# A change to a kernel

A Trainium2 kernel in Tile for eight cores. Each change is traced through the code before it is run; then its result is given, and at the end why.

## The inputs

From the reference program:

~~~python
kernel_name = 'mk_flamingo_gated_d2_seqx_r4_9aa6df'
~~~

The reference program's inputs, by name, type and shape, before any split over the cores:

~~~text
x: bfloat16 [8, 256, 512]
ctx_512: bfloat16 [8, 256, 128]
g_xattn: bfloat16 [2]
g_ffn: bfloat16 [2]
L0_ffn_router_w: bfloat16 [512, 8]
L0_ffn_router_b: bfloat16 [8]
L0_ffn_expert_w: bfloat16 [8, 512, 512]
L0_ffn_expert_b: bfloat16 [8, 512]
L0_ffn_out_w: bfloat16 [512, 512]
L0_ffn_out_b: bfloat16 [512]
L1_xattn_Wq: bfloat16 [512, 512]
L1_xattn_Wkv_expand: bfloat16 [1024, 128]
L1_xattn_Wout: bfloat16 [512, 512]
L1_ffn_w_gate_up: bfloat16 [4096, 512]
L1_ffn_w_down: bfloat16 [512, 2048]
~~~

## The kernel

This version passes the check below.

~~~python
import contextlib
import concourse.bass as bass
import concourse.tile as tile
from concourse import mybir
from concourse.masks import make_identity
BF = mybir.dt.bfloat16
F32 = mybir.dt.float32
I32 = mybir.dt.int32
AF = mybir.ActivationFunctionType
ALU = mybir.AluOpType
AX = mybir.AxisListType
ET = mybir.EngineType
EPS = 1e-5
LIMIT = 70.0
SC0 = 0.25
SC1 = 1.0 / (32.0 ** 0.5)
def input_shard_spec():
    ax = ("core_a", "core_b", "hbm")
    return {"x": (ax, None, None), "ctx_512": (ax, None, None)}
def kernel(tc, ins, outs):
    nc = tc.nc
    out = outs[0]
    es = contextlib.ExitStack()
    with es:
        const = es.enter_context(tc.sbuf_pool(name="const", bufs=1))
        wts = es.enter_context(tc.sbuf_pool(name="wts", bufs=1))
        act = es.enter_context(tc.sbuf_pool(name="act", bufs=1))
        work = es.enter_context(tc.sbuf_pool(name="work", bufs=3))
        psS = es.enter_context(tc.psum_pool(name="psS", bufs=2))
        psM = es.enter_context(tc.psum_pool(name="psM", bufs=2))
        psT = es.enter_context(tc.psum_pool(name="psT", bufs=1))
        cur = [0]
        def bank(name, shape, dt=F32):
            return psT.tile(shape, dt, name=name, tag=f"T{cur[0]}")
        x_sb = act.tile([128, 2, 512], BF, name="x_sb")
        ctx_sb = act.tile([128, 2, 128], BF, name="ctx_sb")
        gts = const.tile([128, 4], BF, name="gts")
        nc.sync.dma_start(out=x_sb[:, 0, :], in_=ins["x"][0, 0:128, :])
        nc.scalar.dma_start(out=ctx_sb[:], in_=ins["ctx_512"][0].rearrange("(t p) c -> p t c", p=128))
        nc.sync.dma_start(out=x_sb[:, 1, :], in_=ins["x"][0, 128:256, :])
        nc.scalar.dma_start(out=gts[:, 0:2], in_=ins["g_xattn"][:].partition_broadcast(128))
        nc.sync.dma_start(out=gts[:, 2:4], in_=ins["g_ffn"][:].partition_broadcast(128))
        ctxT = act.tile([128, 1, 256], BF, name="ctxT")
        nc.sync.dma_start_transpose(out=ctxT[:], in_=ins["ctx_512"][0])
        wkvT = wts.tile([128, 1, 1024], BF, name="wkvT")
        nc.sync.dma_start_transpose(out=wkvT[:], in_=ins["L1_xattn_Wkv_expand"][:, :])
        eb_raw = wts.tile([32, 128], BF, name="eb_raw")
        nc.sync.dma_start(out=eb_raw[:], in_=ins["L0_ffn_expert_b"][:, :].rearrange("e (m p) -> (e m) p", p=128))
        rw = wts.tile([128, 4, 8], BF, name="rw")
        nc.sync.dma_start(out=rw[:], in_=ins["L0_ffn_router_w"][:, :].rearrange("(k p) e -> p k e", p=128))
        rb = wts.tile([1, 8], BF, name="rb")
        nc.sync.dma_start(out=rb[:], in_=ins["L0_ffn_router_b"][:].unsqueeze(0))
        ob = wts.tile([1, 512], BF, name="ob")
        nc.sync.dma_start(out=ob[:], in_=ins["L0_ffn_out_b"][:].unsqueeze(0))
        ew = [wts.tile([128, 4, 512], BF, name=f"ew{e}") for e in range(8)]
        for e in range(8):
            nc.sync.dma_start(out=ew[e][:], in_=ins["L0_ffn_expert_w"][e].rearrange("(k p) d -> p k d", p=128))
        ow = wts.tile([128, 4, 512], BF, name="ow")
        nc.sync.dma_start(out=ow[:], in_=ins["L0_ffn_out_w"][:, :].rearrange("(k p) d -> p k d", p=128))
        wqT = wts.tile([128, 4, 512], BF, name="wqT")
        nc.sync.dma_start_transpose(out=wqT[:], in_=ins["L1_xattn_Wq"][:, :])
        woT = wts.tile([128, 4, 512], BF, name="woT")
        nc.sync.dma_start_transpose(out=woT[:], in_=ins["L1_xattn_Wout"][:, :])
        guT = [wts.tile([128, 4, 1024], BF, name=f"guT{c}") for c in range(4)]
        wdT = [wts.tile([128, 8, 512], BF, name=f"wdT{c}") for c in range(2)]
        for c in (0, 2, 1, 3):
            nc.sync.dma_start_transpose(out=guT[c][:], in_=ins["L1_ffn_w_gate_up"][c * 1024:(c + 1) * 1024, :])
        for c in range(2):
            nc.sync.dma_start_transpose(out=wdT[c][:], in_=ins["L1_ffn_w_down"][:, c * 1024:(c + 1) * 1024])
        es.enter_context(tc.manual_schedule(engines={ET.PE, ET.Activation}))
        sched = contextlib.ExitStack()
        es.enter_context(sched)
        sched.enter_context(tc.manual_schedule(engines={ET.DVE, ET.Pool}))
        mhalf = const.tile([128, 1], F32, name="mhalf")
        nc.gpsimd.memset(mhalf[:], -0.5)
        ident = const.tile([128, 128], BF, name="ident")
        make_identity(nc, ident[:])
        ones1 = const.tile([1, 128], BF, name="ones1")
        nc.gpsimd.memset(ones1[:], 1.0)
        V0 = act.tile([128, 2, 8, 32], BF, name="V0")
        nc.gpsimd.memset(V0[:].rearrange("p a b c -> p (a b c)").bitcast(F32), 0.0)
        nc.gpsimd.memset(V0[:, :, :, 16:17], 1.0)
        V1 = act.tile([128, 2, 16, 33], BF, name="V1")
        nc.gpsimd.memset(V1[:, :, :, 32:33], 1.0)
        wz = const.tile([128, 512], BF, name="wz")
        nc.vector.memset(wz[:].bitcast(F32), 0.0)
        kpad = act.tile([128, 2, 2, 4, 32], BF, name="kpad")
        nc.vector.memset(kpad[:].rearrange("p a b c d -> p (a b c d)").bitcast(F32), 0.0)
        qpad = [act.tile([128, 2, 4, 4, 32], BF, name=f"qpad{t}") for t in range(2)]
        for t in range(2):
            nc.vector.memset(qpad[t][:].rearrange("p a b c d -> p (a b c d)").bitcast(F32), 0.0)
        gt32 = const.tile([128, 4], F32, name="gt32")
        tg_x = [gt32[:, 0:1], gt32[:, 1:2]]
        tg_f = [gt32[:, 2:3], gt32[:, 3:4]]
        tg_fh = const.tile([128, 1], F32, name="tg_fh")
        junk = const.tile([128, 1], F32, name="junk")
        nc.scalar.activation(out=junk[:], in_=mhalf[:], func=AF.Exp)
        warm = psS.tile([128, 512], F32, name="warm", tag="S")
        for i in range(8):
            nc.tensor.matmul(warm[:], lhsT=wz[:, 0:128], rhs=wz[:], start=True, stop=True)
        def rsqrt_var(mv, exact):
            rs = work.tile([128, 1], F32, name="rs", tag="rs")
            nc.vector.tensor_scalar(out=rs[:], in0=mv[:, 1:2], scalar1=EPS, scalar2=None, op0=ALU.add)
            if exact:
                nc.scalar.activation(out=rs[:], in_=rs[:], func=AF.Sqrt)
                nc.vector.reciprocal(out=rs[:], in_=rs[:])
            else:
                nc.gpsimd.tensor_tensor(out=rs[:], in0=rs[:], in1=mhalf[:], op=ALU.pow)
            return rs
        def aggr(st):
            mv = work.tile([128, 2], F32, name="mv", tag="mv")
            nc.vector.bn_aggr(out=mv[:], in_=st)
            return mv
        stat = [act.tile([128, 2], BF, name=f"stat{t}") for t in range(2)]
        statk = act.tile([128, 2, 2], BF, name="statk")
        KT = act.tile([128, 2, 256], BF, name="KT")
        QT = [act.tile([128, 2, 4, 128], BF, name=f"QT{t}") for t in range(2)]
        def q0_norm(t, mv, rs):
            xv = x_sb[:, t, :].rearrange("p (h r j d) -> p h j r d", h=2, r=4, j=4)
            for h in range(2):
                nc.vector.tensor_scalar(out=qpad[t][:, h, :, :, 0:16], in0=xv[:, h], scalar1=mv[:, 0:1], scalar2=rs[:],
                                        op0=ALU.subtract, op1=ALU.mult)
        def q0_T(t, h, eng):
            pq = bank("pq", [128, 4, 128], BF)
            for j in range(4):
                nc.tensor.transpose(pq[:, j, :], qpad[t][:, h, j].rearrange("p r d -> p (r d)"), ident[:])
            if eng == "act":
                nc.scalar.copy(out=QT[t][:, h], in_=pq[:])
            else:
                nc.vector.tensor_copy(out=QT[t][:, h], in_=pq[:])
        def sqmax(outcol, src, n, w):
            sq = work.tile([128, w], BF, name="sq", tag="sq")
            nc.vector.tensor_tensor(out=sq[:], in0=src, in1=src, op=ALU.mult)
            ssum = work.tile([128, n], F32, name="ssum", tag="ssum")
            nc.vector.tensor_reduce(out=ssum[:], in_=sq[:].rearrange("p (n d) -> p n d", n=n), axis=AX.X, op=ALU.add)
            nc.vector.tensor_reduce(out=outcol, in_=ssum[:], axis=AX.X, op=ALU.max)
        def stat_q0(t):
            qs = work.tile([128, 512], BF, name="qs", tag="qs", bufs=2)
            nc.gpsimd.tensor_copy(out=qs[:].rearrange("p (a d) -> p a d", d=16), in_=qpad[t][:].rearrange("p h j r d -> p (h j r) d")[:, :, 0:16])
            return qs
        def scores0(t, h, rp, kt, exact=None):
            s2 = psS.tile([128, 2, 4, 128], F32, name="s2", tag="S")
            for ri in range(2):
                r = rp * 2 + ri
                nc.tensor.matmul(s2[:, ri].rearrange("p j q -> p (j q)"), lhsT=KT[32 * r:32 * r + 32, h, kt * 128:(kt + 1) * 128],
                                 rhs=QT[t][32 * r:32 * r + 32, h].rearrange("p j q -> p (j q)"), start=True, stop=exact is None,
                                 tile_position=(32 * r, 0))
            if exact is not None:
                sel, negmT = exact
                for j in range(4):
                    for ri in range(2):
                        r = rp * 2 + ri
                        nc.tensor.matmul(s2[:, ri, j, :], lhsT=sel[32 * r:32 * r + 32, h * 4 + j, :],
                                         rhs=negmT[32 * r:32 * r + 32, :], start=False, stop=(j == 3), tile_position=(32 * r, 0))
            p = work.tile([128, 2, 4, 128], BF, name="p", tag="P", bufs=8)
            nc.scalar.activation(out=p[:], in_=s2[:], func=AF.Exp, scale=SC0)
            return p
        def av0(po, P, h):
            for kt in range(2):
                for r in range(4):
                    nc.tensor.matmul(po[32 * r:32 * r + 32, :], lhsT=V0[:, kt, h * 4 + r, :], rhs=P[r // 2][kt][:, r % 2].rearrange("p j q -> p (j q)"),
                                     start=(kt == 0), stop=(kt == 1), tile_position=(0, 32 * r))
        def po0():
            return psM.tile([128, 512], F32, name="po", tag="M")
        def normalize0(po, t, h, dst, st=None):
            oT = work.tile([128, 512], BF, name="oT", tag="oT", bufs=2)
            nc.vector.tensor_copy(out=oT[:], in_=po[:])
            pT = bank("pT", [128, 4, 4, 32], BF)
            for j in range(4):
                nc.tensor.transpose(pT[:, j].rearrange("p r d -> p (r d)"), oT[:, j * 128:(j + 1) * 128], ident[:])
            rc = work.tile([128, 4, 4], F32, name="rc", tag="rc")
            nc.vector.reciprocal(out=rc[:], in_=pT[:, :, :, 16])
            on = work.tile([128, 4, 4, 16], F32, name="on", tag="on", bufs=2)
            nc.vector.tensor_tensor(out=on[:].rearrange("p r j d -> p j r d"), in0=pT[:, :, :, 0:16],
                                    in1=rc[:].unsqueeze(3).to_broadcast([128, 4, 4, 16]), op=ALU.mult)
            nc.vector.tensor_tensor(out=dst[:, h * 256:(h + 1) * 256], in0=on[:].rearrange("p a b c -> p (a b c)"),
                                    in1=x_sb[:, t, h * 256:(h + 1) * 256], op=ALU.add)
            if st is not None:
                nc.vector.bn_stats(out=st[:, h, :], in_=dst[:, h * 256:(h + 1) * 256])
        def ln_a(src, st=None, exact=False):
            if st is None:
                st = work.tile([128, 6], F32, name="st", tag="st")
                nc.vector.bn_stats(out=st[:], in_=src)
                st = st[:]
            mv = aggr(st)
            return mv, rsqrt_var(mv, exact)
        def ln_b(src, ms):
            xn = work.tile([128, 512], BF, name="xn", tag="xn", bufs=2)
            nc.vector.tensor_scalar(out=xn[:], in0=src, scalar1=ms[0][:, 0:1], scalar2=ms[1][:], op0=ALU.subtract, op1=ALU.mult)
            return xn
        def ln_c(xn, xT):
            px = bank("px", [128, 4, 128], BF)
            for k in range(4):
                nc.tensor.transpose(px[:, k, :], xn[:, k * 128:(k + 1) * 128], ident[:])
            nc.vector.tensor_copy(out=xT[:], in_=px[:])
        eb = wts.tile([128, 32], F32, name="eb")
        def router_a(xT):
            lg = bank("lg", [128, 8])
            for k in range(4):
                nc.tensor.matmul(lg[:], lhsT=xT[:, k, :], rhs=rw[:, k, :], start=(k == 0), stop=False)
            nc.tensor.matmul(lg[:], lhsT=ones1[:], rhs=rb[:], start=False, stop=True)
            ls = work.tile([128, 8], F32, name="ls", tag="ls")
            nc.vector.tensor_copy(out=ls[:], in_=lg[:])
            mx = work.tile([128, 8], F32, name="mx", tag="mx")
            nc.vector.max(out=mx[:], in_=ls[:])
            dd = work.tile([128, 1], F32, name="dd", tag="dd")
            nc.vector.tensor_tensor(out=dd[:], in0=mx[:, 0:1], in1=mx[:, 1:2], op=ALU.subtract)
            return ls, mx, dd
        def router_b(R):
            nc.scalar.activation(out=R[2][:], in_=R[2][:], func=AF.Tanh, scale=0.5)
        def router_c(R):
            ls, mx, th = R
            c = work.tile([128, 1], F32, name="gc", tag="gc")
            nc.vector.tensor_scalar(out=c[:], in0=th[:], scalar1=-0.5, scalar2=0.5, op0=ALU.mult, op1=ALU.add)
            g1 = work.tile([128, 8], F32, name="g1", tag="g1")
            nc.vector.tensor_scalar(out=g1[:], in0=ls[:], scalar1=mx[:, 0:1], scalar2=th[:], op0=ALU.is_ge, op1=ALU.mult)
            g2 = work.tile([128, 8], F32, name="g2", tag="g2")
            nc.vector.tensor_scalar(out=g2[:], in0=ls[:], scalar1=mx[:, 1:2], scalar2=c[:], op0=ALU.is_ge, op1=ALU.mult)
            gb = work.tile([128, 8], BF, name="gb", tag="gb")
            nc.vector.tensor_tensor(out=gb[:], in0=g1[:], in1=g2[:], op=ALU.add)
            return gb
        def router_d(gb, Gb, eh):
            pg = bank("pg", [128, 4, 128])
            for e in range(4):
                nc.tensor.matmul(pg[:, e, :], lhsT=gb[:, eh * 4 + e:eh * 4 + e + 1].to_broadcast([128, 128]), rhs=ident[:], start=True, stop=True)
            nc.vector.tensor_copy(out=Gb[:, eh * 4:eh * 4 + 4, :], in_=pg[:])
        def exp_mm(e, xT, pool=None, tag="M"):
            ph = (psM if pool is None else pool).tile([128, 4, 128], F32, name="ph", tag=tag)
            for m in range(4):
                for k in range(4):
                    nc.tensor.matmul(ph[:, m, :], lhsT=ew[e][:, k, m * 128:(m + 1) * 128], rhs=xT[:, k, :], start=(k == 0), stop=(k == 3))
            return ph
        def exp_act(e, ph):
            h = work.tile([128, 4, 128], BF, name="h", tag="h", bufs=4)
            for m in range(4):
                nc.scalar.activation(out=h[:, m, :], in_=ph[:, m, :], func=AF.Gelu_apprx_tanh, bias=eb[:, e * 4 + m:e * 4 + m + 1])
            return h
        def exp_acc(e, h, Gb, acc, pool=None):
            gbc = Gb[:, e, :].unsqueeze(1).to_broadcast([128, 4, 128])
            eng, dst, first = (nc.gpsimd, pool, e == 1) if pool is not None and e in (1, 3, 5) else (nc.vector, acc, e == 0)
            if first:
                eng.tensor_tensor(out=dst[:], in0=h[:], in1=gbc, op=ALU.mult)
            else:
                eng.tensor_tensor(out=h[:], in0=h[:], in1=gbc, op=ALU.mult)
                eng.tensor_tensor(out=dst[:], in0=dst[:], in1=h[:], op=ALU.add)
            if pool is not None and e == 6:
                nc.vector.tensor_tensor(out=acc[:], in0=acc[:], in1=pool[:], op=ALU.add)
        def moe_mm(acc):
            po2 = bank("po2", [128, 512])
            for c in range(2):
                cs = slice(c * 256, (c + 1) * 256)
                nc.tensor.matmul(po2[:, cs], lhsT=ones1[:], rhs=ob[:, cs], start=True, stop=False)
                for m in range(4):
                    nc.tensor.matmul(po2[:, cs], lhsT=acc[:, m, :], rhs=ow[:, m, cs], start=False, stop=(m == 3))
            return po2
        def resid(po, scalar, src, dst):
            st = work.tile([128, 2, 6], F32, name="st2", tag="st2", bufs=4)
            for c in range(2):
                cs = slice(c * 256, (c + 1) * 256)
                nc.vector.scalar_tensor_tensor(out=dst[:, cs], in0=po[:, cs], scalar=scalar, in1=src[:, cs], op0=ALU.mult, op1=ALU.add)
                r = nc.vector.bn_stats(out=st[:, c, :], in_=dst[:, cs])
            return st, r.ins
        def moe_out(acc, x1t, dst):
            return resid(moe_mm(acc), tg_f[0], x1t, dst)[0]
        K1T = act.tile([128, 4, 256], BF, name="K1T")
        bones = const.tile([128, 4], BF, name="bones")
        def colmax(outcol, src):
            sq = work.tile([128, 4, 128], BF, name="sq1", tag="sq")
            nc.vector.tensor_tensor(out=sq[:], in0=src, in1=src, op=ALU.mult)
            pn = bank("pn", [128, 4, 4])
            for m in range(4):
                nc.tensor.matmul(pn[:, m, :], lhsT=sq[:, m, :], rhs=bones[:], start=True, stop=True)
            nc.vector.tensor_reduce(out=outcol, in_=pn[:], axis=AX.XY, op=ALU.max)
        def prep_k1(mp):
            pk1 = bank("pk1", [128, 2, 256])
            for mi in range(2):
                m = mp * 2 + mi
                nc.tensor.matmul(pk1[:, mi, :], lhsT=wkvT[:, 0, m * 128:(m + 1) * 128], rhs=ctxT[:, 0, :], start=True, stop=True)
            nc.vector.tensor_copy(out=K1T[:, mp * 2:mp * 2 + 2, :], in_=pk1[:])
        def prep_v1(t):
            pv = bank("pv", [128, 512])
            nc.tensor.matmul(pv[:], lhsT=ctxT[:, 0, t * 128:(t + 1) * 128], rhs=wkvT[:, 0, 512:1024], start=True, stop=True)
            nc.vector.tensor_copy(out=V1[:, t, :, 0:32], in_=pv[:].rearrange("p (h d) -> p h d", h=16))
        def q1(xT, Q1T):
            pq1 = bank("pq1", [128, 4, 128])
            for m in range(4):
                for k in range(4):
                    nc.tensor.matmul(pq1[:, m, :], lhsT=wqT[:, k, m * 128:(m + 1) * 128], rhs=xT[:, k, :], start=(k == 0), stop=(k == 3))
            nc.vector.tensor_copy(out=Q1T[:], in_=pq1[:])
        def s1_mm(t, Q1T, rp, kt, exact=None):
            s2 = psS.tile([128, 2, 4, 128], F32, name="s2b", tag="S")
            if kt == t:
                for ri in range(2):
                    nc.tensor.matmul(s2[:, ri], lhsT=ident[:], rhs=maskT[:].unsqueeze(1).to_broadcast([128, 4, 128]), start=True, stop=False)
            for m in range(4):
                for ri in range(2):
                    r = rp * 2 + ri
                    nc.tensor.matmul(s2[:, ri, m, :], lhsT=K1T[32 * r:32 * r + 32, m, kt * 128:(kt + 1) * 128],
                                     rhs=Q1T[32 * r:32 * r + 32, m, :], start=(kt != t), stop=exact is None and (kt != t or m == 3), tile_position=(32 * r, 0))
                    if exact is not None:
                        sel, negmT = exact
                        nc.tensor.matmul(s2[:, ri, m, :], lhsT=sel[32 * r:32 * r + 32, m, :],
                                         rhs=negmT[32 * r:32 * r + 32, :], start=False, stop=(kt != t or m == 3), tile_position=(32 * r, 0))
            return s2
        def s1_exp(s2):
            p = work.tile([128, 2, 4, 128], BF, name="p1", tag="P", bufs=8)
            nc.scalar.activation(out=p[:], in_=s2[:], func=AF.Exp, scale=SC1)
            return p
        def av1(t, P, rp, ri, po):
            r = rp * 2 + ri
            for m in range(4):
                for kt in range(t + 1):
                    nc.tensor.matmul(po[:, ri, m, :], lhsT=P[kt][:, ri, m, :], rhs=V1[:, kt, m * 4 + r, :], start=(kt == 0), stop=(kt == t))
        def norm1(po, rp, o_sb):
            ov = o_sb[:].rearrange("p (m r) d -> p r m d", r=4)
            rc = work.tile([128, 2, 4], F32, name="rc1", tag="rc1")
            nc.vector.reciprocal(out=rc[:], in_=po[:, :, :, 32])
            nc.vector.tensor_tensor(out=ov[:, rp * 2:rp * 2 + 2], in0=po[:, :, :, 0:32], in1=rc[:].unsqueeze(3).to_broadcast([128, 2, 4, 32]), op=ALU.mult)
        def o1_T(o_sb):
            px = bank("pxo", [128, 4, 128], BF)
            of = o_sb[:].rearrange("p h d -> p (h d)")
            for k in range(4):
                nc.tensor.transpose(px[:, k, :], of[:, k * 128:(k + 1) * 128], ident[:])
            O1T = work.tile([128, 4, 128], BF, name="O1T", tag="O1T", bufs=2)
            nc.vector.tensor_copy(out=O1T[:], in_=px[:])
            return O1T
        def o1_out(O1T, x2t, dst):
            po3 = bank("po3", [128, 512])
            for c in range(2):
                cs = slice(c * 256, (c + 1) * 256)
                for k in range(4):
                    nc.tensor.matmul(po3[:, cs], lhsT=O1T[:, k, :], rhs=woT[:, k, cs], start=(k == 0), stop=(k == 3))
            return resid(po3, tg_x[1], x2t, dst)
        def ffn_up(ip, xT):
            c, o = ip // 4, (ip % 4) * 256
            pgu = psM.tile([128, 2, 2, 128], F32, name="pgu", tag="M")
            for u in range(2):
                for i in range(2):
                    for k in range(4):
                        nc.tensor.matmul(pgu[:, u, i, :], lhsT=guT[u * 2 + c][:, k, o + i * 128:o + (i + 1) * 128], rhs=xT[:, k, :],
                                         start=(k == 0), stop=(k == 3))
            return pgu
        def ffn_h(ip, pgu, hT):
            th = work.tile([128, 2, 128], BF, name="th", tag="th")
            nc.scalar.activation(out=th[:], in_=pgu[:, 0], func=AF.Tanh, scale=0.5)
            sg = work.tile([128, 2, 128], BF, name="sg", tag="sg")
            nc.vector.scalar_tensor_tensor(out=sg[:], in0=th[:], scalar=1.0, in1=pgu[:, 0], op0=ALU.add, op1=ALU.mult)
            nc.vector.tensor_tensor(out=hT[:, ip * 2:ip * 2 + 2, :], in0=pgu[:, 1], in1=sg[:], op=ALU.mult)
        def ffn_down(ip, hT, pd):
            for it in (ip * 2, ip * 2 + 1):
                nc.tensor.matmul(pd[:], lhsT=hT[:, it, :], rhs=wdT[it // 8][:, it % 8, :], start=(it == 0), stop=(it == 15))
        def ffn_fin(pd, x3t, dst):
            nc.vector.scalar_tensor_tensor(out=dst, in0=pd[:], scalar=tg_fh[:], in1=x3t, op0=ALU.mult, op1=ALU.add)
        def unsafe():
            mx = work.tile([1, 8], F32, name="fmx", tag="fmx")
            for g, cols in enumerate(([stat[0][:, 0:1], stat[0][:, 1:2], stat[1][:, 0:1], stat[1][:, 1:2]],
                                      [statk[:, 0, 0:1], statk[:, 1, 0:1], statk[:, 0, 1:2], statk[:, 1, 1:2]])):
                pf = bank("pf", [1, 4, 128])
                for c in range(4):
                    nc.tensor.matmul(pf[:, c, :], lhsT=cols[c], rhs=ident[:], start=True, stop=True)
                nc.vector.tensor_reduce(out=mx[:, g * 4:g * 4 + 4], in_=pf[:], axis=AX.X, op=ALU.max)
            km = work.tile([1, 4], F32, name="fkm", tag="fkm")
            nc.vector.tensor_tensor(out=km[:].rearrange("p (a b) -> p a b", a=2), in0=mx[:].rearrange("p (a s b) -> p a s b", a=2, s=2)[:, :, 0],
                                    in1=mx[:].rearrange("p (a s b) -> p a s b", a=2, s=2)[:, :, 1], op=ALU.max)
            nc.vector.tensor_tensor(out=km[:, 0:2], in0=km[:, 0:2], in1=km[:, 2:4], op=ALU.mult)
            ov = work.tile([1, 2], F32, name="fov", tag="fov")
            for i, sc in enumerate((SC0, SC1)):
                nc.vector.tensor_scalar(out=ov[:, i:i + 1], in0=km[:, i:i + 1], scalar1=(LIMIT / sc) ** 2, scalar2=None, op0=ALU.is_gt)
            fl = act.tile([1, 1], I32, name="fl")
            nc.vector.tensor_tensor(out=fl[:], in0=ov[:, 0:1], in1=ov[:, 1:2], op=ALU.max)
            return fl
        maskT = const.tile([128, 128], BF, name="maskT")
        maskb = const.tile([128, 256], BF, name="maskb")
        def exact_path(t, dst, ep):
            sel = ep.tile([128, 8, 128], BF, name=f"sel{t}", tag="sel")
            selid = ep.tile([128, 8], F32, name=f"selid{t}", tag="selid")
            nc.vector.tensor_reduce(out=selid[:], in_=ident[:].rearrange("p (r c) -> p c r", r=4)[:, 0:8, :], axis=AX.X, op=ALU.add)
            nc.vector.tensor_copy(out=sel[:], in_=selid[:].unsqueeze(2).to_broadcast([128, 8, 128]))
            negm = ep.tile([128, 2, 4, 32], BF, name=f"negm{t}", tag="negm")
            nc.vector.memset(negm[:], 0.0)
            negmT = ep.tile([128, 2, 128], BF, name=f"negmT{t}", tag="negmT")
            for h in range(2):
                for jp in range(2):
                    for rp in range(2):
                        s1 = psS.tile([128, 2, 2, 256], F32, name="s1", tag="S")
                        for jj in range(2):
                            for ri in range(2):
                                r = rp * 2 + ri
                                nc.tensor.matmul(s1[:, ri, jj, :], lhsT=QT[t][32 * r:32 * r + 32, h, jp * 2 + jj, :],
                                                 rhs=KT[32 * r:32 * r + 32, h, :], start=True, stop=True, tile_position=(32 * r, 0))
                        nc.vector.tensor_reduce(out=negm[:, 0, rp * 2:rp * 2 + 2, h * 4 + jp * 2:h * 4 + jp * 2 + 2], in_=s1[:],
                                                axis=AX.X, op=ALU.max, negate=True)
            pm = bank("pm", [128, 128], BF)
            nc.tensor.transpose(pm[:], negm[:, 0].rearrange("p r d -> p (r d)"), ident[:])
            nc.vector.tensor_copy(out=negmT[:, 0, :], in_=pm[:])
            ex = (sel, negmT[:, 0, :])
            for h in range(2):
                po = po0()
                av0(po, [[scores0(t, h, rp, kt, ex) for kt in range(2)] for rp in range(2)], h)
                normalize0(po, t, h, x1[t][:])
            xT = work.tile([128, 4, 128], BF, name="xTe", tag="xT", bufs=3)
            ln_c(ln_b(x1[t][:], ln_a(x1[t][:], exact=True)), xT)
            R = router_a(xT)
            router_b(R)
            gb = router_c(R)
            Gb = work.tile([128, 8, 128], BF, name="Gbe", tag="Gb", bufs=2)
            acc = work.tile([128, 4, 128], BF, name="acce", tag="acc", bufs=2)
            for eh in range(2):
                router_d(gb, Gb, eh)
            for e in range(8):
                exp_acc(e, exp_act(e, exp_mm(e, xT)), Gb, acc)
            moe_out(acc, x1[t][:], x2[t][:])
            xT = work.tile([128, 4, 128], BF, name="xTe", tag="xT", bufs=3)
            ln_c(ln_b(x2[t][:], ln_a(x2[t][:], exact=True)), xT)
            Q1T = work.tile([128, 4, 128], BF, name="Q1Te", tag="Q1T", bufs=2)
            q1(xT, Q1T)
            nk = 128 * (t + 1)
            nmb = 512 // nk
            for mg in range(4 // nmb):
                for rp in range(2):
                    s1 = psS.tile([128, 2, nmb, nk], F32, name="s1b", tag="S")
                    for ri in range(2):
                        nc.tensor.matmul(s1[:, ri], lhsT=ident[:],
                                         rhs=maskb[:, 256 - nk:256].unsqueeze(1).to_broadcast([128, nmb, nk]), start=True, stop=False)
                    for mi in range(nmb):
                        m = mg * nmb + mi
                        for ri in range(2):
                            r = rp * 2 + ri
                            nc.tensor.matmul(s1[:, ri, mi, :], lhsT=Q1T[32 * r:32 * r + 32, m, :],
                                             rhs=K1T[32 * r:32 * r + 32, m, 0:nk], start=False, stop=(mi == nmb - 1), tile_position=(32 * r, 0))
                    nc.vector.tensor_reduce(out=negm[:, 1, rp * 2:rp * 2 + 2, mg * nmb:(mg + 1) * nmb], in_=s1[:], axis=AX.X, op=ALU.max, negate=True)
            pm = bank("pm1", [128, 128], BF)
            nc.tensor.transpose(pm[:], negm[:, 1].rearrange("p r d -> p (r d)"), ident[:])
            nc.vector.tensor_copy(out=negmT[:, 1, :], in_=pm[:])
            ex = (sel, negmT[:, 1, :])
            o_sb = work.tile([128, 16, 32], BF, name="o_sbe", tag="o_sb", bufs=2)
            for rp in range(2):
                P = [s1_exp(s1_mm(t, Q1T, rp, kt, ex)) for kt in range(t + 1)]
                po = bank("po1", [128, 2, 4, 33])
                for ri in range(2):
                    av1(t, P, rp, ri, po)
                norm1(po, rp, o_sb)
            o1_out(o1_T(o_sb), x2[t][:], x3[t][:])
            xT = work.tile([128, 4, 128], BF, name="xTe", tag="xT", bufs=3)
            ln_c(ln_b(x3[t][:], ln_a(x3[t][:], exact=True)), xT)
            hT = work.tile([128, 16, 128], BF, name="hTe", tag="hT", bufs=2)
            for ip in range(8):
                ffn_h(ip, ffn_up(ip, xT), hT)
            pd = bank("pd", [128, 512])
            for ip in range(8):
                ffn_down(ip, hT, pd)
            ffn_fin(pd, x3[t][:], dst)
        x1 = [act.tile([128, 512], F32, name=f"x1_{t}") for t in range(2)]
        x2 = [act.tile([128, 512], F32, name=f"x2_{t}") for t in range(2)]
        x3 = [act.tile([128, 512], F32, name=f"x3_{t}") for t in range(2)]
        mine = [act.tile([128, 512], BF, name=f"mine{t}") for t in range(2)]
        lowp = es.enter_context(nc.allow_low_precision(reason="0/1 selector, bound check"))
        def nt(nm, shape, dt=BF, tag=None, bufs=2):
            return work.tile(shape, dt, name=nm, tag=tag, bufs=bufs)
        st0 = [work.tile([128, 6], F32, name="st", tag="st") for t in range(2)]
        nc.vector.bn_stats(out=st0[0][:], in_=x_sb[:, 0, :])
        mv0 = aggr(st0[0][:])
        rs0 = rsqrt_var(mv0, False)
        nc.vector.bn_stats(out=st0[1][:], in_=x_sb[:, 1, :])
        for t in range(2):
            nc.vector.tensor_copy(out=kpad[:, t, :, :, 0:16], in_=ctx_sb[:, t, :].rearrange("p (h r d) -> p h r d", h=2, r=4))
        pk = bank("pk", [128, 2, 2, 128], BF)
        for t in range(2):
            for h in range(2):
                nc.tensor.transpose(pk[:, h, t, :], kpad[:, t, h].rearrange("p r d -> p (r d)"), ident[:])
        nc.scalar.activation(out=gt32[:], in_=gts[:], func=AF.Tanh)
        nc.scalar.copy(out=KT[:].rearrange("p h (t k) -> p h t k", t=2), in_=pk[:])
        q0_norm(0, mv0, rs0)
        q0_T(0, 0, "dve")
        mv1 = aggr(st0[1][:])
        rs1 = rsqrt_var(mv1, False)
        q0_T(0, 1, "dve")
        for t in range(2):
            nc.vector.tensor_scalar(out=V0[:, t, :, 0:16], in0=ctx_sb[:, t, :].rearrange("p (g d) -> p g d", g=8), scalar1=tg_x[0], scalar2=None, op0=ALU.mult)
        q0_norm(1, mv1, rs1)
        sched.close()
        nc.gpsimd.memset(maskT[:], 0.0)
        nc.gpsimd.affine_select(out=maskT[:], in_=maskT[:], compare_op=ALU.is_ge, fill=-1e30, base=0, pattern=[[1, 128]], channel_multiplier=-1)
        nc.gpsimd.memset(maskb[:], 0.0)
        nc.gpsimd.affine_select(out=maskb[:, 128:256], in_=maskb[:, 128:256], compare_op=ALU.is_ge, fill=-1e30,
                                base=0, pattern=[[-1, 128]], channel_multiplier=1)
        qs = [stat_q0(t) for t in range(2)]
        st1 = [nt("st1", [128, 2, 6], F32, "st1") for t in range(2)]
        xT1 = [nt("xT1", [128, 4, 128], BF, "xT", 3) for t in range(2)]
        Gb = [nt("Gb", [128, 8, 128], BF, "Gb") for t in range(2)]
        acc = [nt("acc", [128, 4, 128], BF, "acc") for t in range(2)]
        accP = [nt("accP", [128, 4, 128], BF, "accP") for t in range(2)]
        xT2 = [nt("xT2", [128, 4, 128], BF, "xT", 3) for t in range(2)]
        Q1T = [nt("Q1T", [128, 4, 128], BF, "Q1T") for t in range(2)]
        o_sb = [nt("o_sb", [128, 16, 32], BF, "o_sb") for t in range(2)]
        xT3 = [nt("xT3", [128, 4, 128], BF, "xT", 3) for t in range(2)]
        hT = [nt("hT", [128, 16, 128], BF, "hT") for t in range(2)]
        def l0(t):
            for h in range(2):
                po = po0()
                for rp in range(2):
                    av0(po, [scores0(t, h, rp, kt) for kt in range(2)], rp, h)
                normalize0(po, t, h, x1[t][:], st1[t])
        def ln(src, xT, st=None):
            ln_c(ln_b(src, ln_a(src, st)), xT)
        def router(t):
            R = router_a(xT1[t])
            router_b(R)
            gb = router_c(R)
            router_d(gb, Gb[t], 0)
            router_d(gb, Gb[t], 1)
        def experts(t, es_):
            for e in es_:
                exp_acc(e, exp_act(e, exp_mm(e, xT1[t])), Gb[t], acc[t])
        def on(t):
            cur[0] = t
        pairs = [(t, h, rp) for t in range(2) for h in range(2) for rp in range(2)]
        PO, PP = {}, {}
        def av_half(b, kt):
            t, h = b // 2, b % 2
            if kt == 0:
                PO[b] = po0()
            for r in range(4):
                nc.tensor.matmul(PO[b][32 * r:32 * r + 32, :], lhsT=V0[:, kt, h * 4 + r, :], rhs=PP[b][r // 2][kt][:, r % 2].rearrange("p j q -> p (j q)"),
                                 start=(kt == 0), stop=(kt == 1), tile_position=(0, 32 * r))
        def fin0(b):
            t, h = b // 2, b % 2
            on(t)
            normalize0(PO[b], t, h, x1[t][:], st1[t])
        for b in range(4):
            t, h = b // 2, b % 2
            PP[b] = [[None, None], [None, None]]
            for i in range(4):
                PP[b][i // 2][i % 2] = scores0(t, h, i // 2, i % 2)
                if b == 0:
                    on(1)
                    if i < 2:
                        q0_T(1, i, "dve")
                    elif i == 2:
                        peb = bank("peb", [128, 32], BF)
                        nc.tensor.transpose(peb[:], eb_raw[:], ident[0:32, 0:32])
                        nc.vector.tensor_copy(out=eb[:], in_=peb[:])
                elif i == 1 or i == 2:
                    av_half(b - 1, i - 1)
                elif i == 3:
                    fin0(b - 1)
                on(0)
                if b == 3 and i == 2:
                    ln(x1[0][:], xT1[0], st1[0][:])
        ph = {}
        R = router_a(xT1[0])
        ph[0, 0] = exp_mm(0, xT1[0], psS, "S")
        router_b(R)
        gb = router_c(R)
        av_half(3, 0)
        av_half(3, 1)
        ph[0, 1] = exp_mm(1, xT1[0], psS, "S")
        fin0(3)
        on(0)
        router_d(gb, Gb[0], 0)
        router_d(gb, Gb[0], 1)
        ph[0, 2] = exp_mm(2, xT1[0])
        on(1)
        ln_c_args = (x1[1][:], xT1[1], st1[1][:])
        for e in range(8):
            if e > 2:
                ph[0, e] = exp_mm(e, xT1[0])
            if e == 3:
                ln(*ln_c_args)
            elif e == 5:
                R = router_a(xT1[1])
            exp_acc(e, exp_act(e, ph[0, e]), Gb[0], acc[0], accP[0])
            if e == 6:
                router_b(R)
                gb = router_c(R)
                router_d(gb, Gb[1], 0)
                router_d(gb, Gb[1], 1)
        S = []
        for e in range(3):
            ph[1, e] = exp_mm(e, xT1[1], *((psS, "S") if e < 2 else ()))
        for e in range(8):
            if e > 2:
                ph[1, e] = exp_mm(e, xT1[1])
            if e == 0:
                on(0)
                st2 = moe_out(acc[0], x1[0][:], x2[0][:])
                ms = ln_a(None, st2[:])
                on(1)
                prep_k1(0)
            elif e == 1:
                xn = ln_b(x2[0][:], ms)
                on(1)
                prep_k1(1)
            elif e == 2:
                prep_v1(0)
            elif e == 3:
                on(1)
                prep_v1(1)
            elif e == 5:
                on(0)
                ln_c(xn, xT2[0])
            elif e == 6:
                q1(xT2[0], Q1T[0])
            elif e == 7:
                S = [s1_mm(0, Q1T[0], rp, 0) for rp in range(2)]
            exp_acc(e, exp_act(e, ph[1, e]), Gb[1], acc[1], accP[1])
        def av_mm(t, rp, P):
            po1 = bank("po1", [128, 2, 4, 33])
            for ri in range(2):
                av1(t, P, rp, ri, po1)
            return po1
        def busy(n):
            w = psM.tile([128, 512], F32, name="w", tag="M")
            for _ in range(n):
                nc.tensor.matmul(w[:], lhsT=wz[:, 0:128], rhs=wz[:], start=True, stop=True)
        sched.enter_context(tc.manual_schedule(engines={ET.DVE, ET.Pool}))
        P0 = [[s1_exp(S[rp])] for rp in range(2)]
        busy(3)
        on(1)
        po2 = moe_mm(acc[1])
        on(0)
        pa = av_mm(0, 0, P0[0])
        busy(1)
        pb = psM.tile([128, 2, 4, 33], F32, name="po1m", tag="M")
        for ri in range(2):
            av1(0, P0[1], 1, ri, pb)
        st2 = resid(po2, tg_f[0], x1[1][:], x2[1][:])[0]
        norm1(pa, 0, o_sb[0])
        norm1(pb, 1, o_sb[0])
        ms = ln_a(None, st2[:])
        busy(2)
        O1T = o1_T(o_sb[0])
        busy(2)
        xn = ln_b(x2[1][:], ms)
        st2 = o1_out(O1T, x2[0][:], x3[0][:])[0]
        ms = ln_a(None, st2[:])
        on(1)
        ln_c(xn, xT2[1])
        q1(xT2[1], Q1T[1])
        on(0)
        xn = ln_b(x3[0][:], ms)
        ln_c(xn, xT3[0])
        busy(2)
        sched.close()
        SB = [s1_mm(1, Q1T[1], 0, kt) for kt in range(2)]
        P1 = [[s1_exp(SB[0]), s1_exp(SB[1])], [None, None]]
        def ffn(t, hook):
            pd = None
            for ip in range(8):
                pgu = ffn_up(ip, xT3[t])
                ffn_h(ip, pgu, hT[t])
                hook(ip)
                on(t)
                if ip >= 2:
                    if pd is None:
                        pd = bank("pd", [128, 512])
                    ffn_down(ip - 2, hT[t], pd)
            ffn_down(6, hT[t], pd)
            ffn_down(7, hT[t], pd)
            ffn_fin(pd, x3[t][:], mine[t][:])
        def hook0(ip):
            on(1)
            if ip == 0:
                P1[1][0] = s1_exp(s1_mm(1, Q1T[1], 1, 0))
                norm1(av_mm(1, 0, P1[0]), 0, o_sb[1])
            elif ip == 1:
                P1[1][1] = s1_exp(s1_mm(1, Q1T[1], 1, 1))
            elif ip == 2:
                norm1(av_mm(1, 1, P1[1]), 1, o_sb[1])
                st["O"] = o1_T(o_sb[1])
            elif ip == 3:
                st["st"], st["late"] = o1_out(st["O"], x2[1][:], x3[1][:])
                st["ms"] = ln_a(None, st["st"][:])
            elif ip == 5:
                ln_c(ln_b(x3[1][:], st["ms"]), xT3[1])
                with tc.issue_after(st["late"]):
                    nc.vector.tensor_scalar(out=tg_fh[:], in0=tg_f[1], scalar1=0.5, scalar2=None, op0=ALU.mult)
        def hook1(ip):
            on(0)
            if ip == 0:
                with tc.issue_after(st["late"]):
                    nc.vector.tensor_reduce(out=bones[:], in_=ident[:].rearrange("p (r c) -> p r c", r=4), axis=AX.X, op=ALU.add)
                    for t in range(2):
                        sqmax(stat[t][:, 0:1], qs[t][:], 32, 512)
                        sqmax(statk[:, 0, t:t + 1], ctx_sb[:, t, :], 8, 128)
            elif ip < 3:
                t = ip - 1
                with tc.issue_after(st["late"]):
                    colmax(stat[t][:, 1:2], Q1T[t][:])
                    colmax(statk[:, 1, t:t + 1], K1T[:, :, t * 128:(t + 1) * 128])
            elif ip == 3:
                st["fl"] = unsafe()
        st = {}
        ffn(0, hook0)
        ffn(1, hook1)
        v = nc.values_load(st["fl"][0:1, 0:1], engines=(ET.PE, ET.Activation, ET.DVE), min_val=0, max_val=1,
                           skip_runtime_bounds_check_because="0/1 compare result")
        with tc.If(v != 0, preferred_fallthrough_block=False):
            with tc.sbuf_pool(name="ex", bufs=1) as ep:
                for t in range(2):
                    exact_path(t, mine[t][:], ep)
        gat = es.enter_context(tc.sbuf_pool(name="gat", bufs=1))
        every = [gat.tile([128, 8, 512], BF, name=f"every{t}") for t in range(2)]
        with tc.collective(replica_groups=[list(range(8))], shared_outs=[e[:] for e in every], sems=2) as cc:
            for t in range(2):
                inc = cc.remote_dma_broadcast_einops(every[t][:], mine[t][:], remote_sem=cc.sems[t], repeat="R p f -> S p R f")
                cc.wait_inc(cc.sems[t], inc, acquire=[every[t][:]])
        for t in range(2):
            nc.sync.dma_start(out=out[:, :, :].rearrange("r (t p) f -> t p r f", t=2)[t], in_=every[t][:])
~~~

## The check

Each version is built for the chip and then run in the instruction-level simulator with its race detector on. The run must end, and the outputs must be finite and agree with the reference within bounds. A version can fail by a data race, a semaphore race, a deadlock, NaN or inf, wrong values, a read of memory that it has not written, or a refusal by the build. The simulator fills memory that was never written with NaN and refuses most reads of bytes that still belong to an earlier tile. Tile gives a tile its slot at its first write; tiles of one tag take their slots in the order in which the code first writes them, while other ready work may be reordered; a deadlock over slots is found when the kernel is built. The race detector takes semaphore waits and drains, with what follows from them, as order. Queue order serves between TensorE's matmuls and transposes, except in the row-tile case below; on another engine it does not order a compute instruction's write after an earlier compute instruction's read, whatever the distance. It also counts as data races, when nothing orders them, two engines on one PSUM bank and 32-partition quadrant, reads included; two matmuls from different row tiles of one tiling mode into one bank and quadrant; and two Pool instructions in which different Q7 cores both read or both write the same 16 partitions, the cores being counted from each operand's start partition. A wait on an engine's compute instruction covers its earlier compute instructions. Most reads of SBUF or PSUM bytes last written under another tensor's name are refused, padding included.

## Change 1, to the kernel above

~~~diff
--- before.py
+++ after.py
@@ -264,19 +264,20 @@
             return resid(moe_mm(acc), tg_f[0], x1t, dst)[0]
         K1T = act.tile([128, 4, 256], BF, name="K1T")
         bones = const.tile([128, 4], BF, name="bones")
-        def colmax(outcol, src):
-            sq = work.tile([128, 4, 128], BF, name="sq1", tag="sq")
+        def col_a(src):
+            sq = work.tile([128, 4, 128], BF, name="sq1", tag="h", bufs=4)
             nc.vector.tensor_tensor(out=sq[:], in0=src, in1=src, op=ALU.mult)
+            return sq
+        def col_b(sq, outcol):
             pn = bank("pn", [128, 4, 4])
             for m in range(4):
                 nc.tensor.matmul(pn[:, m, :], lhsT=sq[:, m, :], rhs=bones[:], start=True, stop=True)
             nc.vector.tensor_reduce(out=outcol, in_=pn[:], axis=AX.XY, op=ALU.max)
-        def prep_k1(mp):
-            pk1 = bank("pk1", [128, 2, 256])
-            for mi in range(2):
-                m = mp * 2 + mi
-                nc.tensor.matmul(pk1[:, mi, :], lhsT=wkvT[:, 0, m * 128:(m + 1) * 128], rhs=ctxT[:, 0, :], start=True, stop=True)
-            nc.vector.tensor_copy(out=K1T[:, mp * 2:mp * 2 + 2, :], in_=pk1[:])
+        def prep_k1(t):
+            pk1 = bank("pk1", [128, 4, 128])
+            for m in range(4):
+                nc.tensor.matmul(pk1[:, m, :], lhsT=wkvT[:, 0, m * 128:(m + 1) * 128], rhs=ctxT[:, 0, t * 128:(t + 1) * 128], start=True, stop=True)
+            nc.vector.tensor_copy(out=K1T[:, :, t * 128:(t + 1) * 128], in_=pk1[:])
         def prep_v1(t):
             pv = bank("pv", [128, 512])
             nc.tensor.matmul(pv[:], lhsT=ctxT[:, 0, t * 128:(t + 1) * 128], rhs=wkvT[:, 0, 512:1024], start=True, stop=True)
@@ -351,14 +352,16 @@
                 nc.tensor.matmul(pd[:], lhsT=hT[:, it, :], rhs=wdT[it // 8][:, it % 8, :], start=(it == 0), stop=(it == 15))
         def ffn_fin(pd, x3t, dst):
             nc.vector.scalar_tensor_tensor(out=dst, in0=pd[:], scalar=tg_fh[:], in1=x3t, op0=ALU.mult, op1=ALU.add)
+        def flag_a(g):
+            cols = ([stat[0][:, 0:1], stat[0][:, 1:2], stat[1][:, 0:1], stat[1][:, 1:2]],
+                    [statk[:, 0, 0:1], statk[:, 1, 0:1], statk[:, 0, 1:2], statk[:, 1, 1:2]])[g]
+            pf = bank("pf", [1, 4, 128])
+            for c in range(4):
+                nc.tensor.matmul(pf[:, c, :], lhsT=cols[c], rhs=ident[:], start=True, stop=True)
+            nc.vector.tensor_reduce(out=fmx[:, g * 4:g * 4 + 4], in_=pf[:], axis=AX.X, op=ALU.max)
+        fmx = const.tile([1, 8], F32, name="fmx")
         def unsafe():
-            mx = work.tile([1, 8], F32, name="fmx", tag="fmx")
-            for g, cols in enumerate(([stat[0][:, 0:1], stat[0][:, 1:2], stat[1][:, 0:1], stat[1][:, 1:2]],
-                                      [statk[:, 0, 0:1], statk[:, 1, 0:1], statk[:, 0, 1:2], statk[:, 1, 1:2]])):
-                pf = bank("pf", [1, 4, 128])
-                for c in range(4):
-                    nc.tensor.matmul(pf[:, c, :], lhsT=cols[c], rhs=ident[:], start=True, stop=True)
-                nc.vector.tensor_reduce(out=mx[:, g * 4:g * 4 + 4], in_=pf[:], axis=AX.X, op=ALU.max)
+            mx = fmx
             km = work.tile([1, 4], F32, name="fkm", tag="fkm")
             nc.vector.tensor_tensor(out=km[:].rearrange("p (a b) -> p a b", a=2), in0=mx[:].rearrange("p (a s b) -> p a s b", a=2, s=2)[:, :, 0],
                                     in1=mx[:].rearrange("p (a s b) -> p a s b", a=2, s=2)[:, :, 1], op=ALU.max)
@@ -459,12 +462,14 @@
             return work.tile(shape, dt, name=nm, tag=tag, bufs=bufs)
         st0 = [work.tile([128, 6], F32, name="st", tag="st") for t in range(2)]
         nc.vector.bn_stats(out=st0[0][:], in_=x_sb[:, 0, :])
+        for t in range(2):
+            nc.vector.tensor_copy(out=kpad[:, t, :, :, 0:16], in_=ctx_sb[:, t, :].rearrange("p (h r d) -> p h r d", h=2, r=4))
         mv0 = aggr(st0[0][:])
         rs0 = rsqrt_var(mv0, False)
         nc.vector.bn_stats(out=st0[1][:], in_=x_sb[:, 1, :])
-        for t in range(2):
-            nc.vector.tensor_copy(out=kpad[:, t, :, :, 0:16], in_=ctx_sb[:, t, :].rearrange("p (h r d) -> p h r d", h=2, r=4))
+        cur[0] = 1
         pk = bank("pk", [128, 2, 2, 128], BF)
+        cur[0] = 0
         for t in range(2):
             for h in range(2):
                 nc.tensor.transpose(pk[:, h, t, :], kpad[:, t, h].rearrange("p r d -> p (r d)"), ident[:])
@@ -534,20 +539,25 @@
                 PP[b][i // 2][i % 2] = scores0(t, h, i // 2, i % 2)
                 if b == 0:
                     on(1)
-                    if i < 2:
-                        q0_T(1, i, "dve")
-                    elif i == 2:
-                        peb = bank("peb", [128, 32], BF)
-                        nc.tensor.transpose(peb[:], eb_raw[:], ident[0:32, 0:32])
-                        nc.vector.tensor_copy(out=eb[:], in_=peb[:])
+                    if i >= 2:
+                        q0_T(1, i - 2, "dve")
                 elif i == 1 or i == 2:
                     av_half(b - 1, i - 1)
-                elif i == 3:
+                elif i == 3 and b > 1:
                     fin0(b - 1)
+                if b == 2 and i == 0:
+                    fin0(0)
                 on(0)
                 if b == 3 and i == 2:
                     ln(x1[0][:], xT1[0], st1[0][:])
+                if b == 1 and i == 3:
+                    on(1)
+                    prep_k1(0)
+                    peb = bank("peb", [128, 32], BF)
+                    nc.tensor.transpose(peb[:], eb_raw[:], ident[0:32, 0:32])
+                    nc.vector.tensor_copy(out=eb[:], in_=peb[:])
         ph = {}
+        on(0)
         R = router_a(xT1[0])
         ph[0, 0] = exp_mm(0, xT1[0], psS, "S")
         router_b(R)
@@ -558,48 +568,41 @@
         fin0(3)
         on(0)
         router_d(gb, Gb[0], 0)
+        ph[0, 2] = exp_mm(2, xT1[0])
+        on(0)
         router_d(gb, Gb[0], 1)
-        ph[0, 2] = exp_mm(2, xT1[0])
-        on(1)
-        ln_c_args = (x1[1][:], xT1[1], st1[1][:])
+        ms1 = ln_a(None, st1[1][:])
         for e in range(8):
             if e > 2:
                 ph[0, e] = exp_mm(e, xT1[0])
-            if e == 3:
-                ln(*ln_c_args)
+            exp_acc(e, exp_act(e, ph[0, e]), Gb[0], acc[0], accP[0])
+            if e == 2:
+                xn1 = ln_b(x1[1][:], ms1)
             elif e == 5:
+                on(1)
+                ln_c(xn1, xT1[1])
+            elif e == 6:
                 R = router_a(xT1[1])
-            exp_acc(e, exp_act(e, ph[0, e]), Gb[0], acc[0], accP[0])
-            if e == 6:
-                router_b(R)
-                gb = router_c(R)
+        router_b(R)
+        gb = router_c(R)
+        S = []
+        for e in range(8):
+            ph[1, e] = exp_mm(e, xT1[1], *((psS, "S") if e < 2 else ()))
+            if e == 1:
+                on(0)
+                po2 = moe_mm(acc[0])
+                on(1)
                 router_d(gb, Gb[1], 0)
+                st2 = resid(po2, tg_f[0], x1[0][:], x2[0][:])[0]
+                ms = ln_a(None, st2[:])
+            elif e == 2:
+                on(1)
                 router_d(gb, Gb[1], 1)
-        S = []
-        for e in range(3):
-            ph[1, e] = exp_mm(e, xT1[1], *((psS, "S") if e < 2 else ()))
-        for e in range(8):
-            if e > 2:
-                ph[1, e] = exp_mm(e, xT1[1])
-            if e == 0:
-                on(0)
-                st2 = moe_out(acc[0], x1[0][:], x2[0][:])
-                ms = ln_a(None, st2[:])
-                on(1)
-                prep_k1(0)
-            elif e == 1:
                 xn = ln_b(x2[0][:], ms)
-                on(1)
-                prep_k1(1)
-            elif e == 2:
-                prep_v1(0)
-            elif e == 3:
-                on(1)
-                prep_v1(1)
-            elif e == 5:
+            elif e == 4:
                 on(0)
                 ln_c(xn, xT2[0])
-            elif e == 6:
+            elif e == 5:
                 q1(xT2[0], Q1T[0])
             elif e == 7:
                 S = [s1_mm(0, Q1T[0], rp, 0) for rp in range(2)]
@@ -615,35 +618,38 @@
                 nc.tensor.matmul(w[:], lhsT=wz[:, 0:128], rhs=wz[:], start=True, stop=True)
         sched.enter_context(tc.manual_schedule(engines={ET.DVE, ET.Pool}))
         P0 = [[s1_exp(S[rp])] for rp in range(2)]
-        busy(3)
         on(1)
+        prep_v1(0)
+        busy(2)
         po2 = moe_mm(acc[1])
         on(0)
         pa = av_mm(0, 0, P0[0])
+        norm1(pa, 0, o_sb[0])
         busy(1)
         pb = psM.tile([128, 2, 4, 33], F32, name="po1m", tag="M")
         for ri in range(2):
             av1(0, P0[1], 1, ri, pb)
+        norm1(pb, 1, o_sb[0])
+        busy(1)
+        on(0)
+        O1T = o1_T(o_sb[0])
         st2 = resid(po2, tg_f[0], x1[1][:], x2[1][:])[0]
-        norm1(pa, 0, o_sb[0])
-        norm1(pb, 1, o_sb[0])
         ms = ln_a(None, st2[:])
-        busy(2)
-        O1T = o1_T(o_sb[0])
-        busy(2)
+        st2 = o1_out(O1T, x2[0][:], x3[0][:])[0]
         xn = ln_b(x2[1][:], ms)
-        st2 = o1_out(O1T, x2[0][:], x3[0][:])[0]
         ms = ln_a(None, st2[:])
         on(1)
+        prep_v1(1)
         ln_c(xn, xT2[1])
+        prep_k1(1)
+        on(0)
+        xn = ln_b(x3[0][:], ms)
+        on(1)
         q1(xT2[1], Q1T[1])
         on(0)
-        xn = ln_b(x3[0][:], ms)
         ln_c(xn, xT3[0])
-        busy(2)
         sched.close()
-        SB = [s1_mm(1, Q1T[1], 0, kt) for kt in range(2)]
-        P1 = [[s1_exp(SB[0]), s1_exp(SB[1])], [None, None]]
+        P1 = [[None, None], [None, None]]
         def ffn(t, hook):
             pd = None
             for ip in range(8):
@@ -655,24 +661,27 @@
                     if pd is None:
                         pd = bank("pd", [128, 512])
                     ffn_down(ip - 2, hT[t], pd)
+            if t == 0:
+                on(1)
+                ln_c(st["xn"], xT3[1])
             ffn_down(6, hT[t], pd)
             ffn_down(7, hT[t], pd)
             ffn_fin(pd, x3[t][:], mine[t][:])
         def hook0(ip):
             on(1)
             if ip == 0:
-                P1[1][0] = s1_exp(s1_mm(1, Q1T[1], 1, 0))
+                P1[0] = [s1_exp(s1_mm(1, Q1T[1], 0, kt)) for kt in range(2)]
+            elif ip == 2:
+                P1[1] = [s1_exp(s1_mm(1, Q1T[1], 1, kt)) for kt in range(2)]
                 norm1(av_mm(1, 0, P1[0]), 0, o_sb[1])
-            elif ip == 1:
-                P1[1][1] = s1_exp(s1_mm(1, Q1T[1], 1, 1))
-            elif ip == 2:
+            elif ip == 4:
                 norm1(av_mm(1, 1, P1[1]), 1, o_sb[1])
+            elif ip == 5:
                 st["O"] = o1_T(o_sb[1])
-            elif ip == 3:
+            elif ip == 6:
                 st["st"], st["late"] = o1_out(st["O"], x2[1][:], x3[1][:])
                 st["ms"] = ln_a(None, st["st"][:])
-            elif ip == 5:
-                ln_c(ln_b(x3[1][:], st["ms"]), xT3[1])
+                st["xn"] = ln_b(x3[1][:], st["ms"])
                 with tc.issue_after(st["late"]):
                     nc.vector.tensor_scalar(out=tg_fh[:], in0=tg_f[1], scalar1=0.5, scalar2=None, op0=ALU.mult)
         def hook1(ip):
@@ -681,14 +690,17 @@
                 with tc.issue_after(st["late"]):
                     nc.vector.tensor_reduce(out=bones[:], in_=ident[:].rearrange("p (r c) -> p r c", r=4), axis=AX.X, op=ALU.add)
                     for t in range(2):
+                        st["q", t] = col_a(Q1T[t][:])
+                        st["k", t] = col_a(K1T[:, :, t * 128:(t + 1) * 128])
                         sqmax(stat[t][:, 0:1], qs[t][:], 32, 512)
                         sqmax(statk[:, 0, t:t + 1], ctx_sb[:, t, :], 8, 128)
-            elif ip < 3:
-                t = ip - 1
-                with tc.issue_after(st["late"]):
-                    colmax(stat[t][:, 1:2], Q1T[t][:])
-                    colmax(statk[:, 1, t:t + 1], K1T[:, :, t * 128:(t + 1) * 128])
-            elif ip == 3:
+            elif 3 <= ip < 5:
+                col_b(st["q", ip - 3], stat[ip - 3][:, 1:2])
+            elif 5 <= ip < 7:
+                col_b(st["k", ip - 5], statk[:, 1, ip - 5:ip - 4])
+                flag_a(0) if ip == 6 else None
+            elif ip == 7:
+                flag_a(1)
                 st["fl"] = unsafe()
         st = {}
         ffn(0, hook0)
~~~

### Trace

1. Hunks in order.
- `colmax` splits into `col_a` (SBUF tag `h`, bufs=4, where it was `sq`) and `col_b` (PSUM tag T0 or T1). `prep_k1(t)` now fills all four m for one 128-column half of `K1T`.
- `unsafe` loses its matmuls to `flag_a(g)`. `fmx` moves to the `const` pool.
- The `kpad` copies move earlier, and `pk` goes to T1.
- In the score loop `q0_T(1, ...)` moves to i=2 and 3, `fin0(0)` to b=2 i=0, and `prep_k1(0)` and `peb` to b=1 i=3.
- In the expert loops `ln` is split into `ms1`, `xn1` and `ln_c`. `router_b` and `router_c` follow the t=0 loop. `router_d(gb, Gb[1], ...)` moves from the t=0 loop into the t=1 loop, and `moe_mm(acc[0])` and the LN steps move within the t=1 loop.
- In the middle section `prep_v1` and `prep_k1(1)` move in and `busy` calls go.
- The hooks are respaced. `ln_c(st["xn"], xT3[1])` moves behind the ffn loop.

2. `col_a` holds four tiles of tag `h`: q0, k0, q1, k1. `col_b` releases them at ip 3 to 6. Four slots hold four tiles of one shape, [128, 4, 128] BF. The expert `h` tiles that held the slots had their last reads in the `exp_acc` calls, traced earlier. A fifth tile appears only in `exact_path`, after ip 6. No slot cycle forms.

3. Is `fmx` complete before `unsafe` reads all 8 columns? `flag_a(0)` at ip 6 writes columns 0:4 and `flag_a(1)` at ip 7 writes 4:8. `unsafe()` is called on the next line. `stat` column 1 is written at ip 3 and 4, `statk[:, 1]` at ip 5 and 6, and both column-0 parts by `sqmax` at ip 0. Each is written before its flag matmul.

4. Score loop and the two `M` slots. PO[0] is created at b=1 i=1 and read by `fin0(0)` at b=2 i=0. PO[1] is created at b=2 i=1 and read by `fin0(1)` at b=2 i=3. PO[2] at b=3 i=1 takes PO[0]'s slot after that read. PO[3], after the loop, takes PO[1]'s slot. `P` has 8 slots: tile 8 (b=2 i=0) needs tile 0, whose reader is `av_half(0, 0)` at b=1 i=1. The in-order PE and Activation streams close no cycle.

5. `ln(x1[0])` at b=3 i=2 reads both halves of `x1[0]`, written by `fin0(0)` and `fin0(1)`, both earlier in the code. `eb` is written at b=1 i=3 and first read by `exp_act(0, ...)` later. `QT[1]` is filled at b=0 and first used at b=2. These moved writers all precede their readers.

6. t=0 expert loop. `Gb[0]` gets both halves from `router_d(gb, Gb[0], 0)` and `router_d(gb, Gb[0], 1)` ahead of the loop. `ms1` follows `fin0(3)`, so both `st1[1]` halves exist. `xn1` is made at e=2, `ln_c(xn1, xT1[1])` uses T1 at e=5, and `router_a(xT1[1])` takes T1 at e=6. `router_b` and `router_c` then produce `gb`. `Gb[1]` has not been written at this point.

7. t=1 loop, first trip, e=0. `ph[1, 0]` is made in psS. The chain `if e == 1 / elif e == 2 / elif e == 4 / elif e == 5 / elif e == 7` has no arm for 0. Does the unchanged last line still run there? The hunk covers old lines 558 to 605 and the next begins at 615, so the nine lines between stay, and the first of them is `exp_acc(e, exp_act(e, ph[1, e]), Gb[1], acc[1], accP[1])`. It runs at e=0.

8. Within that call `gbc = Gb[:, e, :].unsqueeze(1)...` is `Gb[1][:, 0, :]`. For e=0, `eng` is `nc.vector`, `dst` is `acc[1]` and `first` is true, so the instruction is `acc[1] = h * Gb[1][:, 0, :]`. Who wrote those bytes? The only writer of experts 0 to 3 is `router_d(gb, Gb[1], 0)`, now under `if e == 1:`, one trip later. The previous version called it in the t=0 loop at e=6.

9. Could scheduling freedom rescue it? DVE is outside manual scheduling here, but dependencies follow the traced order. The read is recorded first, and the copy in `router_d` becomes a later write that must follow it. The tag `Gb` has two slots, and its only earlier tile is `Gb[0]`, so no other tile supplies valid values under this name. `Gb[1]` has not even received a slot, since that comes with its first write. The read meets unwritten memory on every schedule.

10. Later trips. e=1 writes experts 0 to 3 before reading expert 1. e=2 writes experts 4 to 7 before they are needed. Only expert 0 is exposed, and its product seeds `acc[1]`, which every later sum includes.

11. Remaining places. `S` at e=7 reads `K1T` columns 0:128, covered by `prep_k1(0)`. `prep_v1(0)` precedes `av_mm(0, ...)`. `prep_v1(1)` takes T1 after `resid(po2, ...)` has read `po2`. `prep_k1(1)` precedes `hook0`. `st["xn"]` is set at ip 6, before its use behind the loop. In ffn(1) `pd` sits in T1 while `hook1` uses T0, and `ffn_fin` has read the first `pd`. No further fault appears.

12. Weighing: one fault, certain on every schedule, is the read of `Gb[1][:, 0, :]` before its only writer. It should be reported as a read of never-written memory. NaN in the output would be the consequence if the read were allowed, and a build complaint about the unplaced tile is a lesser possibility. The forecast is a failure by unwritten read.

Verdict before the run: it reads memory that it has not written, or goes out of bounds (chance of passing: 3 in 100).

### Result

The version read memory that it had not written, or went out of bounds.

~~~text
concourse.bass_interp.WorkerFailure: Worker process crashed during simulation: 1 (exit code 1), 2 (exit code 1), 3 (exit code 1), 4 (exit code 1), 5 (exit code 1), 6 (exit code 1), 7 (exit code 1), 8 (exit code 1)
Worker 1 raised RuntimeError: Attempt to read data for sbuf tensor Gb_287 (id: 77) accessed memory that's uninitialized
(The other workers' errors are in this exception's `raised`, and on stderr.)
~~~

## Trying a fix

Steps 7 to 9 found this fault. The message's `Gb_287`, an uninitialized sbuf tensor, is likely `Gb[1]`, read at e=0. A repair can put `router_d(gb, Gb[1], 0)` before that trip's `exp_acc`; an arm for 0 keeps the rest of the respacing.

~~~diff
--- before.py
+++ after.py
@@ -589,9 +589,9 @@
         for e in range(8):
             ph[1, e] = exp_mm(e, xT1[1], *((psS, "S") if e < 2 else ()))
-            if e == 1:
+            if e == 0:
+                router_d(gb, Gb[1], 0)
+            elif e == 1:
                 on(0)
                 po2 = moe_mm(acc[0])
-                on(1)
-                router_d(gb, Gb[1], 0)
                 st2 = resid(po2, tg_f[0], x1[0][:], x2[0][:])[0]
                 ms = ln_a(None, st2[:])
~~~

Experts 0 to 3 are now written before the first read, and experts 4 to 7 still at e=2. `cur[0]` is 1 there, so `pg` takes T1 after the copy of `lg`. TensorE waits for `gb`, which needs only `router_b` and work traced before it, so no cycle closes. The remaining risk is a fault in the respaced hooks or middle section that the early stop hid; recounting their slots shows none. Chance of passing: 88 in 100.

The patched version passed the check.

The pass bears out that the missing writer was the fault and that no second fault hid behind it in this check; the patched version was not run on a chip. The patch cures the fault, since the gates are written before they are read. It gives up a little of the respacing: TensorE meets the wait for `gb` ahead of `moe_mm(acc[0])`. The call could also stand just before the loop.

## Why change 1 failed

The deciding rule, that most reads of never-written memory are refused, this multiply's among them, comes from the check; the code settles the order. Before the change, `router_d` filled both halves of the t=1 gates in the t=0 loop at e=6, ahead of every t=1 `exp_acc`.

On a chip wrong values would be expected (not run): the multiply would take whatever bytes lie there as gates, and its product seeds `acc[1]`, hence `x2[1]` and the output.

The trace in hindsight. The forecast was right, by the right cause. Steps 7 to 9 decided it, and they hold: no arm for e=0, the surviving `exp_acc` line, and the sole writer one trip later. Step 7 rested on inferring a line outside the hunks; the printed kernel has it. Step 10 goes too far in saying that every later sum includes the product of expert 0: those of experts 1, 3 and 5 gather in `accP[1]`, which joins `acc[1]` only at e=6. The final `acc[1]` includes it all the same.

The result confirms that the read is refused in simulation. The checks of the score loop, `fmx` and tag `h` agree with the pass of the patched version, which leaves those lines unchanged, though no run tested them alone.

To carry over. When a producer call moves into one arm of an unrolled loop, run the first trip by hand and check that the unconditional consumer at the loop's end does not read, before that arm has run, bytes that nothing else has written.
